# A change to a kernel

A Trainium2 kernel in raw Bass. Each change is traced through the code before it is run; then its result is given, and at the end why.

## The inputs

From the reference program:

~~~python
kernel_name = 'mk_macaron_d1_jaxref_r8_6294f9'
~~~

The reference program's inputs, by name, type and shape:

~~~text
L0_attn_u: float32 [2, 1024, 512]
L0_attn_Lambda_ri: float32 [64, 2]
L0_attn_p_ri: float32 [64, 2]
L0_attn_q_ri: float32 [64, 2]
L0_attn_Vc_ri: float32 [64, 64, 2]
L0_attn_Ct_ri: float32 [1, 64, 2]
L0_attn_Bp: float32 [64, 1]
L0_attn_D: float32 [1]
L0_attn_log_step: float32 [1]
L0_ffn_gate_q: int32 [1376, 512]
L0_ffn_gate_scale: float32 [1376]
L0_ffn_gate_A: float32 [512, 32]
L0_ffn_gate_B: float32 [32, 1376]
L0_ffn_up_q: int32 [1376, 512]
L0_ffn_up_scale: float32 [1376]
L0_ffn_up_A: float32 [512, 32]
L0_ffn_up_B: float32 [32, 1376]
L0_ffn_down_q: int32 [512, 1376]
L0_ffn_down_scale: float32 [512]
L0_ffn_down_A: float32 [1376, 32]
L0_ffn_down_B: float32 [32, 512]
~~~

## The kernel

This version passes the check below. Parts that the changes do not touch are left out, as marked.

~~~python
from contextlib import ExitStack
import concourse.bass as bass
from concourse import mybir
ALU = mybir.AluOpType
ACT = mybir.ActivationFunctionType
F32, F16, I32 = mybir.dt.float32, mybir.dt.float16, mybir.dt.int32
P = 128
Q_ZERO, Q_STEP, LR_SCALE, EPS = 7.5, 0.005, 0.02, 1e-5
Z_SCALE = 2.0 ** 11
A_SCALE = B_SCALE = 2.0 ** 8
P_SCALE = 2.0 ** 4
H_SCALE = 2.0 ** 2
CHUNKS = [(0, 2), (2, 5), (5, 8), (8, 11)]
def s4_macaron(nc, x_d, state_d, step_d, gq_d, uq_d, dq_d, scales_d, ds_d, a_d, b_d, da_d, db_d,
               omega_d, opk_d, tab_d, out_d):
    T, H = x_d.shape
    I = gq_d.shape[1]
    R = b_d.shape[0] // 4
    NS = state_d.shape[0]
    KH = H // P
    M = -(-I // P)
    LAST = I - (M - 1) * P
    SUBS = T // P
    TILES = T // 512
    TS = 4
    L = H
    rows = [P] * (M - 1) + [LAST]
    EVEN, ODD = (M + 1) // 2, M // 2
    x_v = x_d.rearrange("(s p) h -> p s h", p=P)
    out_v = out_d.rearrange("(s p) h -> p s h", p=P)
    def uses(n, m):
        return n * (EVEN if m % 2 == 0 else ODD) + m // 2
    with ExitStack() as ctx:
        def sb(name, shape, dt=F32):
# ... lines 35 to 41 stand in the diff
        DQ = (M + 1) // 2
# ... lines 43 to 51 stand in the diff
        scales = sb("scales", [P, 2, M])
        d_scale = sb("d_scale", [P, H])
# ... lines 54 to 59 stand in the diff
        veps = sb("veps", [P, TS, 1])
        rstd = sb("rstd", [P, TS, 1])
        minus_half = sb("minus_half", [P, SUBS])
        c_stats = sb("c_stats", [P, 6])
        c_meanvar = sb("c_meanvar", [P, 2])
        c_nmean = sb("c_nmean", [P, SUBS])
        c_bias = sb("c_bias", [P, SUBS])
        c_veps = sb("c_veps", [P, SUBS])
        c_rstd = sb("c_rstd", [P, SUBS])
        zs = sb("zs", [P, 2, H])
        z16 = sb("z16", [P, TS, 2, H], F16)
        p_stack = sb("p_stack", [P, 2, 2, 4, R], F16)
        ident = sb("ident", [P, P])
        ident16 = sb("ident16", [P, P], F16)
        state = sb("state", [NS, 9 + 2 * NS])
        lam, pv, lv, bp, vct = (state[:, 0:2], state[:, 2:4],
                                state[:, 4:8].rearrange("n (i c) -> n i c", i=2),
                                state[:, 8:9], state[:, 9:9 + 2 * NS].rearrange("n (c m) -> n c m", c=2))
        step_in = sb("step_in", [P, 2])
        nlam = sb("nlam", [NS, 2])
        a_step = sb("a_step", [NS, 3])
        rr = sb("rr", [NS, 2, 2])
        omega_im = sb("omega_im", [NS, L])
        w1 = sb("w1", [NS, 8])
        w2 = sb("w2", [NS, 8])
        vt = sb("vt", [NS, 2, 2])
# ... lines 86 to 89 left out
        ones = sb("ones", [1, P])
        k_max = sb("k_max", [1, 1])
        k_scale = sb("k_scale", [P, 2])
# ... lines 93 to 113 left out
        tg, tu, g32, u32, silu, h32 = parts(work, [(P, 2, 512)] * 6)
        b_raw, a_raw = parts(work, [(P, 2, I), (P, KH, 2 * R)])
        da_raw, db_raw = parts(hT, [(P, M, R), (P, H)], start=raw_at)
        den, dsq, res = parts(dq_raw, [(NS, 2, L), (NS, 2, L), (NS, 2, L)])
        tab, omega_re = parts(gq_raw, [(P, 2, KH, L), (NS, 2, L)])
        phase, ptmp, toep, dtmp, dsum, czT_low = parts(
# ... lines 120 to 122 left out
        cz16 = cz16.bitcast(F16).rearrange("p (j a h) -> p j a h", j=TS, a=2)
        czT = [t.bitcast(F16).rearrange("p (j a k t) -> p j a k t", j=TS, a=2, k=KH)
               for t in (czT_low, czT_high)]
        toep16 = toep16.bitcast(F16).rearrange("p (a m) -> p a m", a=2)
# ... lines 127 to 135 left out
        s_kin = sem("s4_inputs_loaded")
# ... lines 137 to 143 left out
        s_dcast = sem("down_cast")
# ... lines 145 to 149 left out
        s_dhi = sem("low_rank_down_hi_ready")
        s_dw = sem("low_rank_down_ready")
        s_k = sem("dve_s4_step")
        s_kp = sem("pool_s4_step")
# ... lines 154 to 159 stand in the diff
        s_phase = sem("s4_phase_ready")
        s_toep = sem("s4_toeplitz_mm")
        s_tcopy = sem("s4_toeplitz_copied")
        s_masked = sem("s4_toeplitz_masked")
        s_max = sem("s4_toeplitz_max")
        s_maxmm = sem("s4_max_everywhere")
        s_split = sem("s4_toeplitz_split")
        class Ffn:
            def __init__(self):
                def s(what):
                    return sem(f"ffn_{what}")
# ... lines 171 to 173 left out
                self.zs, self.zhi, self.z16 = s("zs"), s("z_hi"), s("z16")
                self.tp0, self.xT0 = s("first_x_transposed"), s("first_xT_ready")
                self.xT = [s(f"xT_sub{j}_ready") for j in range(4)]
# ... lines 177 to 183 stand in the diff
                self.d_mm, self.d_read = two("d_mm"), two("d_read")
                self.dl_mm, self.dsum, self.x_out = s("dl_mm"), s("dsum"), s("x_updated")
        f = Ffn()
        c_agg, c_var, c_rs, c_nb = (sem("conv_aggregated"), sem("conv_var"), sem("conv_rstd"),
                                    sem("conv_bias"))
        c_zs, c_zhi = sem("conv_zs"), sem("conv_z_hi")
        c_z16, c_z16_rest = sem("conv_first_z16"), sem("conv_other_z16")
# ... lines 191 to 197 stand in the diff
        def after(eng, semaphore, count):
            if not isinstance(count, int) or count > 0:
                eng.wait_ge(semaphore, count)
        def p_bank(n, j):
            return bank[4 + j % 3] if isinstance(n, int) and n == 0 else bank[1]
# ... lines 203 to 207 left out
        block = ctx.enter_context(nc.Block())
# ... lines 209 to 211 left out
        def _(sp):
# ... lines 213 to 224 left out
            sp.dma_start(da_raw, da_d).then_inc(s_lrd, 16)
            sp.dma_start(db_raw, db_d).then_inc(s_lrd, 16)
            sp.dma_start(d_scale[:, :], ds_d.partition_broadcast(P)).then_inc(s_lrd, 16)
            sp.dma_start(dq_raw[:, :, :],
                         dq_d[0:DQ * P, :].rearrange("(m p) h -> p m h", p=P)).then_inc(s_dq[0], 16)
            sp.dma_start(state[:, :], state_d).then_inc(s_kin, 16)
            sp.dma_start(omega_im[:, :], omega_d[2, :].partition_broadcast(NS)).then_inc(s_kin, 16)
            sp.dma_start(opk[:, :, :], opk_d).then_inc(s_kin, 16)
            sp.dma_start(X[:, 2 * TS:SUBS, :], x_v[:, 2 * TS:SUBS, :]).then_inc(s_xrest[1], 16)
            sp.wait_ge(s_dcast, DQ)
            sp.dma_start(dq_raw[:, 0:M - 1 - DQ, :],
                         dq_d[DQ * P:(M - 1) * P, :].rearrange("(m p) h -> p m h", p=P)).then_inc(s_dq[1], 16)
            sp.dma_start(dq_raw[0:LAST, M - 1 - DQ, :], dq_d[(M - 1) * P:I, :]).then_inc(s_dq[1], 16)
            sp.wait_ge(s_gcast, len(CHUNKS))
            sp.dma_start(tab, tab_d.rearrange("c (k p) m -> p c k m", p=P)).then_inc(s_tab, 16)
            sp.dma_start(omega_re, omega_d[0:2, :].partition_broadcast(NS)).then_inc(s_tab, 16)
            def transpose(n, what, j):
                cols = slice(j * P, (j + 1) * P)
                if what == "x":
                    sp.wait_ge(f.z16, n * TS + j + 1)
                    sp.sem_inc(s_released, 1)
                    sp.dma_start(xT[:, :, :, cols].rearrange("p a k t -> p (a k) t"),
                                 z16[:, j, :, :].rearrange("p a h -> p (a h)"), transpose=True)\
                        .then_inc(f.xT[j], 16)
                else:
                    sp.wait_ge(f.p_stack, n * TS + j + 1)
                    sp.sem_inc(s_released, 1)
                    sp.dma_start(PT[:, :, cols], p_stack[:, j % 2, :, :, :].rearrange("p g a r -> p (g a r)"),
                                 transpose=True).then_inc(f.PT[j % 2], 16)
            def transposes(n):
                sp.wait_ge(f.ul_mm, n * M)
# ... lines 256 to 277 left out
            with sp.Fori(0, SUBS) as s:
                sp.wait_ge(f.x_out, s + (SUBS + 1))
                sp.dma_start(out_v[:, bass.ds(s, 1), :], X[:, bass.ds(s, 1), :]).then_inc(s_out, 16)
            sp.wait_ge(s_out, 16 * SUBS)
        @block.gpsimd
        def _(pool):
            pool.memset(minus_half[:, :], -0.5).then_inc(s_const, 1)
            pool.memset(ones[:, :], 1.0).then_inc(s_const, 1)
            pool.memset(ident[:, :], 0.0).then_inc(s_const, 1)
            pool.memset(ident16[:, :], 0.0).then_inc(s_const, 1)
# ... lines 288 to 305 left out
            def link(ins):
                steps[0] += 1
                ins.then_inc(s_kp, 1)
                pool.wait_ge(s_kp, steps[0])
            def s4_norms_real():
                pool.wait_ge(s_kin, 48)
# ... lines 312 to 314 left out
                link(pool.tensor_scalar(a_step[:, 1:2], a_step[:, 0:1], 2.0, None, ALU.mult))
                link(pool.tensor_tensor(a_step[:, 2:3], nlam[:, 0:1], a_step[:, 1:2], ALU.subtract))
                pool.tensor_scalar(den[:, 0, :], omega_re[:, 0, :], a_step[:, 1:2], None, ALU.mult)
                pool.tensor_scalar(dsq[:, 0, :], omega_re[:, 1, :], nlam[:, 0:1], None, ALU.mult)
                link(pool.tensor_scalar(dsq[:, 1, :], omega_im[:, :], lam[:, 1:2], None, ALU.mult))
                link(pool.tensor_tensor(den[:, 0, :], den[:, 0, :], dsq[:, 0, :], ALU.add))
                link(pool.tensor_tensor(den[:, 0, :], den[:, 0, :], dsq[:, 1, :], ALU.add))
            def s4_norms_imag():
                pool.tensor_scalar(den[:, 1, :], omega_im[:, :], a_step[:, 2:3], None, ALU.mult)
                link(pool.tensor_scalar(dsq[:, 1, :], omega_re[:, 1, :], nlam[:, 1:2], None, ALU.mult))
                link(pool.tensor_tensor(den[:, 1, :], den[:, 1, :], dsq[:, 1, :], ALU.add))
                pool.tensor_tensor(dsq[:, 0, :], den[:, 0, :], den[:, 0, :], ALU.mult)
                link(pool.tensor_tensor(dsq[:, 1, :], den[:, 1, :], den[:, 1, :], ALU.mult))
# ... lines 328 to 332 left out
            pool.tensor_scalar(ub_w[:, :], b_raw[:, 1, :], B_SCALE, 0.0, ALU.mult, ALU.add).then_inc(s_bhi[1], 1)
            for c in range(1, len(CHUNKS)):
                cast_gate(c)
            for m in range(M):
                if m == DQ:
# ... lines 338 to 344 stand in the diff
            tile_rstds(1, range(3, TS))
            s4_norms_imag()
            with pool.Fori(2, TILES) as n:
# ... lines 348 to 355 left out
            def conv_low(i):
                b, j = i % 2, i % TS
                pool.wait_ge(c_zhi, i + 1)
                pool.tensor_tensor(cz16[:, j, 1, :], czs[:, b, :], cz16[:, j, 0, :], ALU.subtract)\
                    .then_inc(c_z16_rest, 1)
            conv_rstds(0, slice(0, SUBS - TS))
            pool.wait_ge(s_tcopy, 1)
            pool.affine_select(out=toep[:, 0:P], in_=toep[:, 0:P], compare_op=ALU.is_ge, fill=0.0, base=0,
                               pattern=[[1, P]], channel_multiplier=-1).then_inc(s_masked, 1)
            for i in range(TS, SUBS):
                conv_low(i)
                if i == 2 * TS - 1:
                    conv_rstds(1, slice(SUBS - TS, SUBS))
                if i - TS - 1 in LN_STEP:
                    q = LN_STEP[i - TS - 1]
                    ln_rstd(SUBS + q, q)
            with pool.Fori(TILES + 1, 2 * TILES) as n:
                tile_rstds(n)
        @block.scalar
        def _(act):
# ... lines 376 to 379 left out
            nc.scalar.activation(a_step[:, 0:1], step_in[0:NS, 0:1], ACT.Exp, scale=-1.0).then_inc(s_exp, 1)
            def p_high(n, j):
                act.wait_ge(f.p_mm, n * TS + j + 1)
                if isinstance(n, int) and n * TS + j < TS + 2:
                    after(act, f.p_t0, n * TS + j - 1)
                else:
                    act.wait_ge(f.PT[j % 2], (n - 1) * 32 + j // 2 * 16)
                for slot, part in ((0, 0), (3, 0), (2, 1)):
                    last = nc.scalar.activation(
                        p_stack[:, j % 2, :, slot, :],
                        p_bank(n, j)[:, part * 2 * R:(part + 1) * 2 * R].rearrange("p (g r) -> p g r", g=2),
                        ACT.Copy, scale=P_SCALE / (Z_SCALE * A_SCALE))
                last.then_inc(f.p_hi, 1)
            def p_out(j):
                act.wait_ge(f.p_t0, j + 1)
# ... lines 395 to 405 stand in the diff
                                     bank[bank_t][:, :].bitcast(F16).rearrange("p (a k t) -> p a k t", a=2, k=KH),
                                     ACT.Copy).then_inc(f.xT0, 1)
            def scaled(out, in_, g, m):
                return nc.scalar.activation(out, in_, ACT.Copy, scale=scales[0:rows[m], g, m:m + 1])
            def h_high(n, m):
                b, r = m % 2, rows[m]
                act.wait_ge(f.h[b], uses(n, m) + 1)
                nc.scalar.activation(hT[0:r, m, 0, :], h32[0:r, b, :], ACT.Copy, scale=H_SCALE)\
                    .then_inc(f.hhi[b], 1)
            def tile(n, more, s4=False):
                for m in range(M):
                    b, r, k = m % 2, rows[m], uses(n, m)
                    act.wait_ge(f.g_mm, n * M + m + 1)
                    after(act, f.g[b], k)
                    scaled(tg[0:r, b, :], bank[0][0:r, :], 0, m).then_inc(f.tg[b], 1)
                    if m:
                        h_high(n, m - 1)
                    act.wait_ge(f.u_mm, n * M + m + 1)
                    after(act, f.u[b], k)
                    scaled(tu[0:r, b, :], bank[1][0:r, :], 1, m).then_inc(f.tu[b], 1)
                    act.wait_ge(f.g[b], k + 1)
                    after(act, f.h[b], k)
                    nc.scalar.activation(silu[0:r, b, :], g32[0:r, b, :], ACT.Silu).then_inc(f.silu[b], 1)
# ... lines 429 to 442 stand in the diff
                act.wait_ge(c_nb, 1 + i // (SUBS - TS))
                if i >= 2:
                    wait_z16(act, i - 2)
                nc.scalar.activation(czs[:, b, :], X[:, i, :], ACT.Identity, bias=c_bias[:, i:i + 1],
                                     scale=c_rstd[:, i:i + 1]).then_inc(c_zs, 1)
                act.wait_ge(c_zs, i + 1)
                if i >= TS:
                    before = i - TS
                    act.wait_ge(c_zT[before % (2 * TS)], before // (2 * TS) * 16 + 16)
                nc.scalar.activation(cz16[:, j, 0, :], czs[:, b, :], ACT.Copy).then_inc(c_zhi, 1)
            def cast_up(c):
                act.wait_ge(s_q[c], 32)
                cols = slice(CHUNKS[c][0] * P, min(CHUNKS[c][1] * P, I))
                nc.scalar.activation(uw[:, :, cols], uq_raw[:, :, cols], ACT.Copy, bias=-Q_ZERO)\
# ... lines 457 to 461 left out
            nc.scalar.activation(gb_w[:, :], b_raw[:, 0, :], ACT.Copy, scale=B_SCALE).then_inc(s_bhi[0], 1)
# ... lines 463 to 484 left out
            with act.Fori(TILES + 1, 2 * TILES - 1) as n:
                tile(n, True)
            tile(2 * TILES - 1, False)
        @block.vector
        def _(dve):
# ... lines 490 to 497 left out
            def ln_apply(n, j, s):
                b, k = j % 2, n * TS + j
                after(dve, f.z16, k - 1)
                dve.wait_ge(f.rstd, k + 1)
                V.tensor_scalar(zs[:, b, :], at(s), meanvar[:, j, 0:1], rstd[:, j, :],
                                ALU.subtract, ALU.mult).then_inc(f.zs, 1)
                dve.wait_ge(f.zs, k + 1)
                if isinstance(n, int) and n == 1:
                    dve.wait_ge(f.tp0, j + 1)
                else:
                    after(dve, f.xT[j], (n - 1) * 16)
                V.tensor_copy(z16[:, j, 0, :], zs[:, b, :]).then_inc(f.zhi, 1)
                dve.wait_ge(f.zhi, k + 1)
                V.tensor_tensor(z16[:, j, 1, :], zs[:, b, :], z16[:, j, 0, :], ALU.subtract)\
                    .then_inc(f.z16, 1)
            def p_split(n, j):
                dve.wait_ge(f.p_hi, n * TS + j + 1)
                V.scalar_tensor_tensor(p_stack[:, j % 2, :, 1, :],
# ... lines 516 to 525 stand in the diff
                V.scalar_tensor_tensor(hT[0:r, m, 1, :], h32[0:r, b, :], H_SCALE, hT[0:r, m, 0, :],
                                       ALU.mult, ALU.subtract).then_inc(f.hlo[b], 1)
            def down_read(n, j):
# ... lines 529 to 535 stand in the diff
                s = k - base * TS
# ... lines 537 to 543 stand in the diff
                if base == 0:
                    dve.drain()
                    V.bn_stats(c_stats[:, :], at(s))
                    dve.drain()
                    V.bn_aggr(c_meanvar[:, :], c_stats[:, :]).then_inc(c_agg, 1)
                    dve.wait_ge(c_agg, s + 1)
                    V.tensor_scalar(c_nmean[:, bass.ds(s, 1)], c_meanvar[:, 0:1], -1.0, None, ALU.mult)
                    V.tensor_scalar(c_veps[:, bass.ds(s, 1)], c_meanvar[:, 1:2], EPS, 1.0 / Z_SCALE ** 2,
                                    ALU.add, ALU.mult).then_inc(c_var, 1)
            def tile(n, base, more, s4=False):
                c = LR_SCALE / (P_SCALE * B_SCALE)
                k0 = (n + 1) * TS
                x0 = k0 - base * TS
                for m in range(M):
                    b, r, k = m % 2, rows[m], uses(n, m)
                    dve.wait_ge(f.tg[b], k + 1)
                    dve.wait_ge(f.gl_mm, n * M + m + 1)
                    after(dve, f.silu[b], k)
                    V.scalar_tensor_tensor(g32[0:r, b, :], bank[2][0:r, :], c, tg[0:r, b, :],
# ... lines 563 to 565 left out
                    if isinstance(n, int) and n == 0 and m == 1:
                        dve.wait_ge(s_xrest[0], 16)
                    if isinstance(n, int) and n == 0 and m == 2:
                        down_b()
                    if isinstance(n, int) and n == 0 and m == 4:
                        down_a()
                    dve.wait_ge(f.tu[b], k + 1)
                    dve.wait_ge(f.ul_mm, n * M + m + 1)
                    after(dve, f.h[b], k)
                    V.scalar_tensor_tensor(u32[0:r, b, :], bank[3][0:r, :], c, tu[0:r, b, :],
# ... lines 576 to 578 left out
                    after(dve, f.hlo[b], k)
                    V.tensor_tensor(h32[0:r, b, :], silu[0:r, b, :], u32[0:r, b, :], ALU.mult)\
                        .then_inc(f.h[b], 1)
                    if more and m in (1, 3, 6, 8):
                        j = (1, 3, 6, 8).index(m)
                        ln_stats(k0 + j, j, x0 + j)
                    if more and m in (5, 7):
                        j = (5, 7).index(m)
                        ln_apply(n + 1, j, x0 + j)
                    if s4:
# ... lines 589 to 595 left out
                            s4_roots()
                        if m in (6, 8):
                            s4_phase(m - 6, m - 4)
                h_low(n, M - 1)
# ... lines 600 to 630 stand in the diff
                dve.wait_ge(s_ahi, 1)
                V.scalar_tensor_tensor(a_w[:, :, 2 * R:4 * R], a_raw, A_SCALE, a_w[:, :, 0:2 * R],
                                       ALU.mult, ALU.subtract).then_inc(s_aw, 1)
            def low_rank_b(g):
                w, last = (gb_w, ub_w)[g], slice(3 * R, 4 * R)
                dve.wait_ge(s_bhi[g], 1)
                V.scalar_tensor_tensor(w[last, :], b_raw[last, g, :], B_SCALE, w[last, :],
                                       ALU.mult, ALU.subtract).then_inc(s_bw, 1)
            def down_b():
                dve.wait_ge(s_lrd, 48)
                last = slice(3 * R, 4 * R)
                V.tensor_scalar(d_scale[:, :], d_scale[:, :], 0.5 * Q_STEP / H_SCALE, None, ALU.mult)
                V.tensor_scalar(db_w[:, :], db_raw, B_SCALE, None, ALU.mult).then_inc(s_dhi, 1)
                dve.wait_ge(s_dhi, 1)
# ... lines 645 to 655 stand in the diff
                steps[0] += 1
                ins.then_inc(s_k, 1)
                dve.wait_ge(s_k, steps[0])
# ... lines 659 to 665 stand in the diff
                    V.tensor_scalar(vt[:, 0, :], rr[:, 1, :], li, None, ALU.mult)
                    link(V.tensor_scalar(vt[:, 1, :], rr[:, 0, :], li, None, ALU.mult))
                    V.scalar_tensor_tensor(w1[:, 2 * i:2 * i + 2], rr[:, 0, :], lr, vt[:, 0, :],
                                           ALU.mult, ALU.add)
                    link(V.scalar_tensor_tensor(w1[:, 4 + 2 * i:6 + 2 * i], rr[:, 1, :], lr, vt[:, 1, :],
                                                ALU.mult, ALU.subtract))
                V.tensor_scalar(w2[:, 0:4], w1[:, 4:8], -1.0, None, ALU.mult)
                V.tensor_copy(w2[:, 4:8], w1[:, 0:4])
            def s4_inverse(half):
                dve.wait_ge(s_den, 1)
                cols = slice(half * L // 2, (half + 1) * L // 2)
# ... lines 677 to 682 left out
            def product(o, ar, ai, br, bi):
# ... lines 684 to 686 left out
                link(V.tensor_tensor(cw[:, 15, :], ai, br, ALU.mult))
                V.tensor_tensor(cw[:, o, :], cw[:, 12, :], cw[:, 13, :], ALU.subtract)
                link(V.tensor_tensor(cw[:, o + 1, :], cw[:, 14, :], cw[:, 15, :], ALU.add))
            def s4_sums():
                dve.wait_ge(s_cauchy, 1)
                link(V.tensor_copy(cs[:, :, :], bank[5][:, 0:8 * KH].rearrange("p (k c) -> p k c", c=8)))
# ... lines 693 to 695 left out
                link(V.tensor_scalar(cw[:, 4, :], cw[:, 4, :], 1.0, None, ALU.add))
            def s4_roots():
# ... lines 698 to 700 left out
                link(V.reciprocal(cw[:, 7, :], cw[:, 6, :]))
                V.tensor_tensor(cw[:, 8, :], cw[:, 4, :], cw[:, 7, :], ALU.mult)
                link(V.scalar_tensor_tensor(cw[:, 9, :], cw[:, 5, :], -1.0, cw[:, 7, :],
                                            ALU.mult, ALU.mult))
                product(10, cw[:, 2, :], cw[:, 3, :], cw[:, 8, :], cw[:, 9, :])
                V.tensor_tensor(cw[:, 0, :], cs[:, :, 0], cw[:, 10, :], ALU.subtract)
                link(V.tensor_tensor(cw[:, 1, :], cs[:, :, 4], cw[:, 11, :], ALU.subtract))
                link(V.tensor_scalar(cw[:, 2:4, :], cw[:, 0:2, :], 2.0 / (L * Z_SCALE), None, ALU.mult))
            def s4_phase(k0, k1):
                dve.wait_ge(s_tab, 32)
                for k in range(k0, k1):
                    at_r, at_i = cw[:, 2, k:k + 1], cw[:, 3, k:k + 1]
                    cos, sin = tab[:, 0, k, 0:P], tab[:, 1, k, 0:P]
                    V.tensor_scalar(ptmp[:, 0, :], sin, at_i, None, ALU.mult)
                    link(V.tensor_scalar(ptmp[:, 1, :], cos, at_i, None, ALU.mult))
                    V.scalar_tensor_tensor(phase[:, 0, k, :], cos, at_r, ptmp[:, 0, :], ALU.mult, ALU.add)
                    link(V.scalar_tensor_tensor(phase[:, 1, k, :], sin, at_r, ptmp[:, 1, :],
                                                ALU.mult, ALU.subtract))
# ... lines 719 to 721 left out
            def s4_diagonal():
# ... lines 723 to 725 left out
                V.scalar_tensor_tensor(toep[:, 0:P], ident[:, :], d_col[:, :], toep[:, 0:P],
                                       ALU.mult, ALU.add).then_inc(s_masked, 1)
            def s4_maximum():
                dve.wait_ge(s_masked, 2)
                V.tensor_reduce(k_max[:, :], toep[0:1, :], mybir.AxisListType.X, ALU.max,
# ... lines 731 to 737 stand in the diff
                V.tensor_tensor(toep16[:, 1, :], toep[:, :], toep16[:, 0, :], ALU.subtract).then_inc(s_split, 1)
            def conv_low(i):
                b, j = i % 2, i % TS
                dve.wait_ge(c_zhi, i + 1)
                V.tensor_tensor(cz16[:, j, 1, :], czs[:, b, :], cz16[:, j, 0, :], ALU.subtract)\
                    .then_inc(c_z16, 1)
            def conv_add(i):
                j = i % TS
                dve.wait_ge(c_mm[j], i // TS + 1)
                V.scalar_tensor_tensor(X[:, i, :], c_bank[j][:, :], k_scale[:, 0:1], X[:, i, :],
                                       ALU.mult, ALU.add).then_inc(c_out[j], 1)
# ... lines 749 to 755 left out
            p_split(0, 0)
            low_rank_b(0)
            p_split(0, 1)
# ... lines 759 to 761 left out
            p_split(0, 2)
            p_split(0, 3)
# ... lines 764 to 766 left out
            with dve.Fori(1, TILES - 1) as n:
                tile(n, 0, True)
            tile(TILES - 1, 0, False, s4=True)
            for i in range(SUBS):
                if i in LN_STEP:
                    q = LN_STEP[i]
                    dve.wait_ge(c_out[q], 1)
# ... lines 774 to 779 left out
            for j in range(TS):
                dve.wait_ge(c_out[j], SUBS // TS)
            tile(TILES, TILES, True)
            with dve.Fori(TILES + 1, 2 * TILES - 1) as n:
                tile(n, TILES, True)
            tile(2 * TILES - 1, TILES, False)
        @block.tensor
        def _(pe):
            mm = nc.tensor.matmul
            def x_transpose(j, k, bank_t):
                pe.wait_ge(f.z16, k + 1)
                after(pe, f.xT0, k - 1)
                dst = bank[bank_t][:, :].bitcast(F16).rearrange("p (a k t) -> p a k t", a=2, k=KH)
                for a in range(2):
                    for c in range(KH):
                        last = nc.tensor.transpose(dst[:, a, c, :], z16[:, j, a, c * P:(c + 1) * P],
                                                   ident16[:, :])
                last.then_inc(f.tp0, 1)
            def p_product(n, j):
                if isinstance(n, int) and n == 0:
                    pe.wait_ge(f.xT0, j + 1)
                else:
                    pe.wait_ge(f.xT[j], n * 16)
                if not (isinstance(n, int) and n == 0 and j < 3):
                    pe.wait_ge(f.p_stack, j - 2 if isinstance(n, int) and n == 0 else n * TS + j)
                for c in range(KH):
                    for a in range(2):
                        last = mm(p_bank(n, j)[:, 0:4 * R], xT[:, a, c, j * P:(j + 1) * P], a_w[:, c, :],
                                  start=(c == 0 and a == 0), stop=(c == KH - 1 and a == 1))
                last.then_inc(f.p_mm, 1)
            def p_transpose(j):
                pe.wait_ge(f.p_stack, j + 1)
                after(pe, f.PT0, j)
                for g in range(2):
# ... lines 814 to 851 stand in the diff
                    before = uses(n, m - 1) + 1 if m else n * EVEN
                    cols = slice(m * P, m * P + r)
                    def product(g):
                        w, dst, done = ((gw, bank[0], f.g_mm), (uw, bank[1], f.u_mm))[g]
# ... lines 856 to 861 stand in the diff
                            for a in range(2):
                                last = mm(dst[0:r, :], w[:, c, cols], xT[:, a, c, :],
                                          start=(c == 0 and a == 0), stop=(c == KH - 1 and a == 1))
                        last.then_inc(done, 1)
                    def low_rank(g):
                        w, dst, done = ((gb_w, bank[2], f.gl_mm), (ub_w, bank[3], f.ul_mm))[g]
                        after(pe, (f.g, f.u)[g][pb], before)
                        if m == 0 and g == 0:
                            if isinstance(n, int) and n == 0:
                                pe.wait_ge(f.PT0, TS)
                            else:
                                for b in range(2):
# ... lines 874 to 882 stand in the diff
                    if not started:
                        product(0)
                    if not late:
# ... lines 886 to 889 left out
                        low_rank(0)
                    low_rank(1)
                    if s4 and m == 2:
# ... lines 893 to 929 stand in the diff
                    last = mm(bank[5][:, cols], res[:, 1, k * P:(k + 1) * P], w2[:, :], start=False, stop=True)
                last.then_inc(s_cauchy, 1)
            def toeplitz(n):
# ... lines 933 to 950 stand in the diff
                        last = mm(c_bank[j][:, c * P:L], czT[i // TS % 2][:, j, a, c, :],
                                  toep16[:, t, 0:L - c * P],
                                  start=(c == 0 and a == 0 and t == 0), stop=(c == KH - 1 and t == 1))
                last.then_inc(c_mm[j], 1)
            pe.wait_ge(s_ident, 2)
            def first_products(j):
                pe.wait_ge(f.xT0, j + 1)
                cols = slice(j * P, (j + 1) * P)
                for g, w in enumerate((gw, uw)):
                    pe.wait_ge((s_gcast, s_ucast)[g], 1)
                    for c in range(KH):
                        for a in range(2):
                            last = mm(bank[g][:, cols], w[:, c, 0:P], xT[:, a, c, cols],
                                      start=(c == 0 and a == 0), stop=(c == KH - 1 and a == 1))
                    if j == TS - 1:
                        last.then_inc((f.g_mm, f.u_mm)[g], 1)
# ... lines 967 to 973 left out
            p_product(0, 0)
            p_product(0, 1)
            p_transpose(0)
            first_products(2)
            p_product(0, 2)
            p_transpose(1)
            p_product(0, 3)
# ... lines 981 to 997 left out
def kernel(**inputs):
# ... lines 999 to 1003 left out
    H = a["L0_attn_u"].shape[-1]
    I = a["L0_ffn_gate_q"].shape[0]
    M = -(-I // P)
# ... lines 1007 to 1021 left out
    tab = _np.stack([_np.cos(angle), _np.sin(angle)]).astype(_np.float32)
# ... lines 1023 to 1046 left out
~~~

## The check

Each version is built for the chip and then run in the instruction-level simulator with its race detector on. The run must end, and the outputs must be finite and agree with the reference within bounds. A version can fail by a data race, a semaphore race, a deadlock, NaN or inf, wrong values, a read of memory that it has not written, or a refusal by the build. The simulator fills memory that was never written with NaN and refuses most reads of bytes that still belong to an earlier tile.

## Change 1, to the kernel above

~~~diff
--- before.py
+++ after.py
@@ -35,7 +35,9 @@
             return ctx.enter_context(nc.sbuf_tensor(name, shape, dt))
         def sem(name):
             return ctx.enter_context(nc.semaphore(name))
-        bank = [ctx.enter_context(nc.psum_tensor(f"bank{i}", [P, 512], F32)) for i in range(8)]
+        bank = [ctx.enter_context(nc.psum_tensor(f"bank{i}", [P, 512], F32)) for i in range(4)]
+        down_acc = [ctx.enter_context(nc.psum_tensor(f"down_acc{b}", [P, 2, 512], F32)) for b in range(2)]
+        bank += [down_acc[b][:, h, :] for b in range(2) for h in range(2)]
         X = sb("X", [P, SUBS, H])
         gq_raw = sb("gq_raw", [P, KH, I], I32)
         uq_raw = sb("uq_raw", [P, KH, I], I32)
@@ -43,9 +45,10 @@
         dq_raw = sb("dq_raw", [P, DQ, H], I32)
         gw = sb("gw", [P, KH, I], F16)
         uw = sb("uw", [P, KH, I], F16)
-        dw = sb("dw", [P, M, H], F16)
+        HH = H // 2
+        HALF = HH + 2 * R
+        dw = sb("dw", [P, M, 2, HALF], F16)
         a_w = sb("a_w", [P, KH, 4 * R], F16)
-        da_w = sb("da_w", [P, M, 4, R], F16)
         gb_w = sb("gb_w", [P, I], F16)
         ub_w = sb("ub_w", [P, I], F16)
         db_w = sb("db_w", [P, H], F16)
@@ -54,6 +57,7 @@
         xT = sb("xT", [P, 2, KH, 512], F16)
         PT = sb("PT", [P, 2, 512], F16)
         PdT = sb("PdT", [P, 512], F16)
+        pd_stack = sb("pd_stack", [P, 2, 4, R], F16)
         hT = sb("hT", [P, M, 2, 512], F16)
         stats = sb("stats", [P, 6])
         meanvar = sb("meanvar", [P, TS, 2])
@@ -154,6 +158,7 @@
         s_den = sem("s4_norms_ready")
         s_inverse = sem("s4_inverses_ready")
         s_bmm = sem("s4_b_mm")
+        s_bread = sem("s4_b_copied")
         s_exp = sem("s4_step_exp")
         s_res = sem("s4_resolvents_ready")
         s_cauchy = sem("s4_cauchy_mm")
@@ -177,7 +182,8 @@
                 self.p_mm, self.p_hi, self.p_stack = s("p_mm"), s("p_hi"), s("p_stack")
                 self.p_t0, self.PT0 = s("first_p_transposed"), s("first_PT_ready")
                 self.PT = two("PT_ready")
-                self.pd_mm, self.pd_hi, self.pd_out = s("pd_mm"), s("pd_hi"), s("pd_ready")
+                self.pd_mm, self.pd_hi, self.pd_stack = s("pd_mm"), s("pd_hi"), s("pd_stack")
+                self.pd_t, self.pd_out = s("pd_transposed"), s("PdT_ready")
                 self.g_mm, self.gl_mm, self.u_mm, self.ul_mm = s("g_mm"), s("gl_mm"), s("u_mm"), s("ul_mm")
                 self.tg, self.tu, self.g, self.u = two("tg"), two("tu"), two("g"), two("u")
                 self.silu, self.h, self.hhi, self.hlo = two("silu"), two("h"), two("hhi"), two("hlo")
@@ -191,7 +197,7 @@
         c_zT = [sem(f"conv_zT_{j}_ready") for j in range(2 * TS)]
         c_mm = [sem(f"conv_mm_{j}") for j in range(TS)]
         c_out = [sem(f"conv_out_{j}") for j in range(TS)]
-        c_bank = [bank[4], bank[5], bank[2], bank[3]]
+        c_bank = bank[4:8]
         AHEAD = TS + 2
         LN_STEP = {TS - 1 + 2 * q: q for q in range(TS)}
         P_STEP = {2 * TS + 2 * q: q for q in range(TS)}
@@ -338,7 +344,8 @@
                     tile_rstds(1, range(0, 2))
                 if m in (0, DQ):
                     pool.wait_ge(s_dq[m // DQ], 16 if m == 0 else 32)
-                pool.tensor_scalar(dw[0:rows[m], m, :], dq_raw[0:rows[m], m % DQ, :], -Q_ZERO, 1.0,
+                pool.tensor_scalar(dw[0:rows[m], m, :, 0:HH],
+                                   dq_raw[0:rows[m], m % DQ, :].rearrange("p (c h) -> p c h", c=2), -Q_ZERO, 1.0,
                                    ALU.add, ALU.mult).then_inc(s_dcast, 1)
             tile_rstds(1, range(2, 3))
             s4_norms_real()
@@ -395,11 +402,19 @@
                 nc.scalar.activation(PT[:, :, j * P:(j + 1) * P],
                                      bank[7][:, 0:P].bitcast(F16).rearrange("p (a t) -> p a t", a=2),
                                      ACT.Copy).then_inc(f.PT0, 1)
-            def pd_high(n):
-                act.wait_ge(f.pd_mm, n + 1)
-                after(act, f.dl_mm, n * TS)
-                nc.scalar.activation(PdT[:, :], bank[0][:, :], ACT.Copy,
-                                     scale=1.0 / (H_SCALE * A_SCALE)).then_inc(f.pd_hi, 1)
+            def pd_high(n, j):
+                k = n * TS + j
+                act.wait_ge(f.pd_mm, k + 1)
+                after(act, f.pd_t, k - 1)
+                for slot, col in ((0, 0), (3, 0), (2, R)):
+                    last = nc.scalar.activation(pd_stack[:, j % 2, slot, :], down_acc[j % 2][:, 0, HH + col:HH + col + R],
+                                                ACT.Copy, scale=1.0 / (H_SCALE * A_SCALE))
+                last.then_inc(f.pd_hi, 1)
+            def pd_copy(n, j):
+                act.wait_ge(f.pd_t, n * TS + j + 1)
+                after(act, f.dl_mm, n * TS + j)
+                nc.scalar.activation(PdT[:, j * P:(j + 1) * P], bank[3][:, 0:P // 2].bitcast(F16), ACT.Copy)\
+                    .then_inc(f.pd_out, 1)
             def x_out(j, k, bank_t):
                 act.wait_ge(f.tp0, k + 1)
                 nc.scalar.activation(xT[:, :, :, j * P:(j + 1) * P],
@@ -429,14 +444,19 @@
                     if isinstance(n, int) and n == 0 and m in (0, 2, 4):
                         cast_up(1 + m // 2)
                 h_high(n, M - 1)
-                pd_high(n)
-                if more:
-                    for j in range(TS):
+                for j in range(TS):
+                    pd_high(n, j)
+                    pd_copy(n, j)
+                    if more:
                         p_high(n + 1, j)
+                    if s4 and j == 1:
+                        act.wait_ge(s_toep, 1)
+                        nc.scalar.activation(toep[:, :], bank[0][:, :], ACT.Copy).then_inc(s_tcopy, 1)
+                    if s4 and j == 2:
+                        for i in range(2):
+                            conv_norm(i)
                 if s4:
-                    act.wait_ge(s_toep, 1)
-                    nc.scalar.activation(toep[:, :], bank[2][:, :], ACT.Copy).then_inc(s_tcopy, 1)
-                    for i in range(AHEAD):
+                    for i in range(2, AHEAD):
                         conv_norm(i)
             def conv_norm(i):
                 b, j = i % 2, i % TS
@@ -516,10 +536,11 @@
                                        p_bank(n, j)[:, 0:2 * R].rearrange("p (g r) -> p g r", g=2),
                                        P_SCALE / (Z_SCALE * A_SCALE), p_stack[:, j % 2, :, 0, :],
                                        ALU.mult, ALU.subtract).then_inc(f.p_stack, 1)
-            def pd_split(n):
-                dve.wait_ge(f.pd_hi, n + 1)
-                V.scalar_tensor_tensor(PdT[R:2 * R, :], bank[0][R:2 * R, :], 1.0 / (H_SCALE * A_SCALE),
-                                       PdT[R:2 * R, :], ALU.mult, ALU.subtract).then_inc(f.pd_out, 1)
+            def pd_split(n, j):
+                dve.wait_ge(f.pd_hi, n * TS + j + 1)
+                V.scalar_tensor_tensor(pd_stack[:, j % 2, 1, :], down_acc[j % 2][:, 0, HH:HH + R],
+                                       1.0 / (H_SCALE * A_SCALE), pd_stack[:, j % 2, 0, :],
+                                       ALU.mult, ALU.subtract).then_inc(f.pd_stack, 1)
             def h_low(n, m):
                 b, r = m % 2, rows[m]
                 dve.wait_ge(f.hhi[b], uses(n, m) + 1)
@@ -529,7 +550,8 @@
                 b, k = j % 2, n * TS + j
                 dve.wait_ge(f.d_mm[b], n * 2 + j // 2 + 1)
                 after(dve, f.dsum, k - 1)
-                V.tensor_tensor(dtmp[:, b, :], bank[4 + b][:, :], d_scale[:, :], ALU.mult)\
+                V.tensor_tensor(dtmp[:, b, :].rearrange("p (c h) -> p c h", c=2), down_acc[b][:, :, 0:HH],
+                                d_scale[:, :].rearrange("p (c h) -> p c h", c=2), ALU.mult)\
                     .then_inc(f.d_read[b], 1)
             def down_add(n, j, base):
                 b, k = j % 2, n * TS + j
@@ -537,7 +559,7 @@
                 dve.wait_ge(f.dl_mm, k + 1)
                 after(dve, f.x_out, k)
                 dve.wait_ge(f.d_read[b], n * 2 + j // 2 + 1)
-                V.scalar_tensor_tensor(dsum[:, :], bank[6][:, :], 0.5 * LR_SCALE / B_SCALE,
+                V.scalar_tensor_tensor(dsum[:, :], bank[2][:, :], 0.5 * LR_SCALE / B_SCALE,
                                        dtmp[:, b, :], ALU.mult, ALU.add).then_inc(f.dsum, 1)
                 dve.wait_ge(f.dsum, k + 1)
                 V.tensor_tensor(at(s), at(s), dsum[:, :], ALU.add).then_inc(f.x_out, 1)
@@ -600,31 +622,31 @@
                 if more:
                     for j in (2, 3):
                         ln_apply(n + 1, j, x0 + j)
-                pd_split(n)
-                if more:
-                    p_split(n + 1, 0)
-                    p_split(n + 1, 1)
-                down_read(n, 0)
-                if more:
-                    p_split(n + 1, 2)
-                down_add(n, 0, base)
-                if more:
-                    p_split(n + 1, 3)
-                down_read(n, 1)
-                down_add(n, 1, base)
+                for j in (0, 1):
+                    pd_split(n, j)
+                    if more:
+                        p_split(n + 1, j)
+                    down_read(n, j)
+                    down_add(n, j, base)
                 if s4:
                     s4_diagonal()
                     s4_maximum()
-                    for i in range(TS):
-                        conv_low(i)
-                        if i == 1:
-                            s4_split()
                 if isinstance(n, int) and n == 0:
                     s4_vectors()
                     s4_inverse(0)
                 for j in (2, 3):
+                    pd_split(n, j)
+                    if more:
+                        p_split(n + 1, j)
                     down_read(n, j)
                     down_add(n, j, base)
+                    if s4 and j == 2:
+                        s4_split()
+                        conv_low(0)
+                        conv_low(1)
+                if s4:
+                    conv_low(2)
+                    conv_low(3)
             def low_rank_a():
                 dve.wait_ge(s_lr, 16)
                 V.tensor_scalar(a_w[:, :, 0:2 * R], a_raw, A_SCALE, None, ALU.mult).then_inc(s_ahi, 1)
@@ -645,11 +667,9 @@
                 V.scalar_tensor_tensor(db_w[last, :], db_raw[last, :], B_SCALE, db_w[last, :],
                                        ALU.mult, ALU.subtract)
             def down_a():
-                for slot in (0, 1, 3):
-                    hi = V.tensor_scalar(da_w[:, :, slot, :], da_raw, A_SCALE, None, ALU.mult)
-                hi.then_inc(s_dhi, 1)
+                V.tensor_scalar(dw[:, :, 0, HH:HH + R], da_raw, A_SCALE, None, ALU.mult).then_inc(s_dhi, 1)
                 dve.wait_ge(s_dhi, 2)
-                V.scalar_tensor_tensor(da_w[:, :, 2, :], da_raw, A_SCALE, da_w[:, :, 0, :],
+                V.scalar_tensor_tensor(dw[:, :, 0, HH + R:HALF], da_raw, A_SCALE, dw[:, :, 0, HH:HH + R],
                                        ALU.mult, ALU.subtract).then_inc(s_dw, 1)
             steps = [0]
             def link(ins):
@@ -659,7 +679,7 @@
             def s4_vectors():
                 dve.wait_ge(s_kin, 48)
                 dve.wait_ge(s_bmm, 1)
-                V.tensor_copy(rr[:, :, 0], bank[7][0:NS, 0:2])
+                V.tensor_copy(rr[:, :, 0], bank[0][0:NS, 0:2]).then_inc(s_bread, 1)
                 link(V.tensor_copy(rr[:, :, 1], pv))
                 for i in range(2):
                     lr, li = lv[:, i, 0:1], lv[:, i, 1:2]
@@ -731,7 +751,7 @@
                                 apply_absolute_value=True).then_inc(s_max, 1)
             def s4_split():
                 dve.wait_ge(s_maxmm, 1)
-                link(V.tensor_scalar(k_scale[:, 0:1], bank[3][:, 0:1], 1e-30, 2.0 ** -13, ALU.max, ALU.mult))
+                link(V.tensor_scalar(k_scale[:, 0:1], bank[1][:, 0:1], 1e-30, 2.0 ** -13, ALU.max, ALU.mult))
                 link(V.reciprocal(k_scale[:, 1:2], k_scale[:, 0:1]))
                 link(V.tensor_scalar(toep[:, :], toep[:, :], k_scale[:, 1:2], None, ALU.mult))
                 link(V.tensor_copy(toep16[:, 0, :], toep[:, :]))
@@ -814,38 +834,37 @@
                     last = nc.tensor.transpose(bank[7][:, g * P // 2:(g + 1) * P // 2].bitcast(F16),
                                                p_stack[:, j % 2, g, :, :].rearrange("p a r -> p (a r)"), ident16[:, :])
                 last.then_inc(f.p_t0, 1)
-            def pd_product(n, half):
-                if half == 0:
-                    pe.wait_ge(f.tg[(M - 1) % 2], uses(n, M - 1) + 1)
-                    pe.wait_ge(f.hlo[0], uses(n, M - 3) + 1)
-                    pe.wait_ge(f.hlo[1], uses(n, M - 4) + 1)
-                for m in (range(0, DQ), range(DQ, M))[half]:
-                    if m >= M - 2:
-                        pe.wait_ge(f.hlo[m % 2], uses(n, m) + 1)
+            def h_ready(n, m):
+                if m in (0, 1):
+                    pe.wait_ge(f.hlo[m], uses(n, M - 3 - m) + 1)
+                if m >= M - 2:
+                    pe.wait_ge(f.hlo[m % 2], uses(n, m) + 1)
+            def down_pass(n, j, c, blocks):
+                b, width = j % 2, (HALF, HH)[c]
+                if c == 0 and blocks[0] == 0:
+                    after(pe, f.d_read[b], n * 2 + j // 2)
+                for m in blocks:
+                    if j == 0 and c == 0:
+                        h_ready(n, m)
+                        if isinstance(n, int) and n == 0:
+                            pe.wait_ge(s_dcast, m + 1)
                     for a in range(2):
-                        last = mm(bank[0][:, :], da_w[0:rows[m], m, :, :].rearrange("p a r -> p (a r)"),
-                                  hT[0:rows[m], m, a, :], start=(m == 0 and a == 0),
+                        last = mm(down_acc[b][:, c, 0:width], hT[0:rows[m], m, a, j * P:(j + 1) * P],
+                                  dw[0:rows[m], m, c, 0:width], start=(m == 0 and a == 0),
                                   stop=(m == M - 1 and a == 1))
-                if half:
-                    last.then_inc(f.pd_mm, 1)
+                if blocks[-1] == M - 1:
+                    last.then_inc((f.pd_mm, f.d_mm[b])[c], 1)
+            def pd_transpose(n, j):
+                pe.wait_ge(f.pd_stack, n * TS + j + 1)
+                after(pe, f.pd_out, n * TS + j)
+                nc.tensor.transpose(bank[3][:, 0:P // 2].bitcast(F16),
+                                    pd_stack[:, j % 2, :, :].rearrange("p a r -> p (a r)"), ident16[:, :])\
+                    .then_inc(f.pd_t, 1)
             def down_low(n, j):
-                pe.wait_ge(f.pd_out, n + 1)
+                pe.wait_ge(f.pd_out, n * TS + j + 1)
                 after(pe, f.dsum, n * TS + j)
-                mm(bank[6][:, :], PdT[:, j * P:(j + 1) * P], db_w[:, :], start=True, stop=True)\
+                mm(bank[2][:, :], PdT[:, j * P:(j + 1) * P], db_w[:, :], start=True, stop=True)\
                     .then_inc(f.dl_mm, 1)
-            def down_half(n, j, half):
-                b = j % 2
-                if half == 0:
-                    after(pe, f.d_read[b], n * 2 + j // 2)
-                for m in (range(0, DQ), range(DQ, M))[half]:
-                    if j == 0 and isinstance(n, int) and n == 0:
-                        pe.wait_ge(s_dcast, m + 1)
-                    for a in range(2):
-                        last = mm(bank[4 + b][:, :], hT[0:rows[m], m, a, j * P:(j + 1) * P],
-                                  dw[0:rows[m], m, :], start=(m == 0 and a == 0),
-                                  stop=(m == M - 1 and a == 1))
-                if half:
-                    last.then_inc(f.d_mm[b], 1)
             def tile(n, more, s4=False, first=False):
                 for m in range(M):
                     r, pb = rows[m], (m - 1) % 2 if m else (M - 1) % 2
@@ -856,6 +875,8 @@
                         after(pe, (f.tg, f.tu)[g][pb], before)
                         if m == 0 and g == 1:
                             pe.wait_ge(f.p_stack, n * TS + TS)
+                        if m == 0 and g == 0 and not (isinstance(n, int) and n == 0):
+                            pe.wait_ge(s_bread, 1)
                         if isinstance(n, int) and n == 0:
                             pe.wait_ge((s_gcast, s_ucast)[g], 1 + sum(m >= m1 for _, m1 in CHUNKS))
                         for c in range(KH):
@@ -874,9 +895,8 @@
                                     pe.wait_ge(f.PT[b], n * 32)
                         if isinstance(n, int) and n == 0 and m == 0:
                             pe.wait_ge(s_bw, g + 1)
-                        if first and m == 0 and n != 0:
-                            for out_read in c_out:
-                                pe.wait_ge(out_read, SUBS // TS)
+                        if m == 0 and g == 0:
+                            after(pe, f.dsum, n * TS)
                         mm(dst[0:r, :], w[:, cols], PT[:, g, :], start=True, stop=True).then_inc(done, 1)
                     late = first and m == 0
                     started = late and n == 0
@@ -893,37 +913,32 @@
                         cauchy(n)
                 if isinstance(n, int) and n == 0:
                     pe.wait_ge(s_dw, 1)
-                    pe.wait_ge(s_kin, 48)
-                    for c in range(2):
-                        last = mm(bank[7][0:NS, c:c + 1], vct[:, c, :], bp, start=True, stop=True)
-                    last.then_inc(s_bmm, 1)
-                pd_product(n, 0)
-                pd_product(n, 1)
-                if more:
-                    p_product(n + 1, 0)
-                down_half(n, 0, 0)
-                if more:
-                    p_product(n + 1, 1)
-                down_half(n, 0, 1)
-                down_low(n, 0)
-                down_half(n, 1, 0)
-                if more:
-                    p_product(n + 1, 2)
-                if s4:
-                    toeplitz(n)
-                down_half(n, 1, 1)
-                down_low(n, 1)
-                if more:
-                    p_product(n + 1, 3)
-                for j in (2, 3):
-                    down_half(n, j, 0)
-                    down_half(n, j, 1)
-                    down_low(n, j)
+                if first and n != 0:
+                    for out_read in c_out:
+                        pe.wait_ge(out_read, SUBS // TS)
+                EARLY = range(0, M - 2)
+                LATE = range(M - 2, M)
+                for j in range(TS):
+                    down_pass(n, j, 0, EARLY)
+                    down_pass(n, j, 0, LATE)
+                    if more:
+                        p_product(n + 1, j)
+                    if j == 0 and isinstance(n, int) and n == 0:
+                        pe.wait_ge(s_kin, 48)
+                        for c in range(2):
+                            last = mm(bank[0][0:NS, c:c + 1], vct[:, c, :], bp, start=True, stop=True)
+                        last.then_inc(s_bmm, 1)
+                    if s4 and j == 1:
+                        toeplitz(n)
+                    down_pass(n, j, 1, EARLY)
                     if s4 and j == 2:
                         toeplitz_max()
+                    pd_transpose(n, j)
+                    down_pass(n, j, 1, LATE)
+                    down_low(n, j)
             def cauchy(n):
                 pe.wait_ge(s_res, 1)
-                pe.wait_ge(f.d_read[1], n * 2)
+                pe.wait_ge(f.d_read[0], n * 2)
                 for k in range(KH):
                     cols = slice(8 * k, 8 * k + 8)
                     mm(bank[5][:, cols], res[:, 0, k * P:(k + 1) * P], w1[:, :], start=True, stop=False)
@@ -933,18 +948,18 @@
                 pe.wait_ge(s_phase, 1)
                 for k in range(KH):
                     for c in range(2):
-                        last = mm(bank[2][:, :], phase[:, c, k, :], tab[:, c, k, :],
+                        last = mm(bank[0][:, :], phase[:, c, k, :], tab[:, c, k, :],
                                   start=(k == 0 and c == 0), stop=(k == KH - 1 and c == 1))
                 last.then_inc(s_toep, 1)
             def toeplitz_max():
                 pe.wait_ge(s_const, 4)
                 pe.wait_ge(s_max, 1)
-                mm(bank[3][:, 0:1], ones[:, :], k_max[:, :], start=True, stop=True).then_inc(s_maxmm, 1)
+                mm(bank[1][:, 0:1], ones[:, :], k_max[:, :], start=True, stop=True).then_inc(s_maxmm, 1)
             def conv_product(i):
                 j = i % TS
                 pe.wait_ge(c_zT[i % (2 * TS)], i // (2 * TS) * 16 + 16)
-                if i < 2:
-                    pe.wait_ge(f.d_read[i], 2 * TILES)
+                if i < TS:
+                    pe.wait_ge(f.d_read[i // 2], 2 * TILES)
                 after(pe, c_out[j], i // TS)
                 for c in range(KH):
                     for a, t in (0, 0), (1, 0), (0, 1):
~~~

### Trace

1. The diff in order.
 - PSUM: `bank` 0–3 stay single. `down_acc[b]` is `[P, 2, 512]`, so banks 4,5 are `down_acc[0]` and banks 6,7 are `down_acc[1]`.
 - SBUF: `dw` becomes `[P, M, 2, HALF]`, `da_w` goes, `pd_stack` comes.
 - Semaphores: `s_bread`, `pd_stack` and `pd_t` are new.
 - `c_bank` is banks 4–7.
 - Pool casts into `dw[..., 0:HH]`.
 - ACT: `pd_high(n, j)` and a new `pd_copy`; `toep` copied from bank 0; two `conv_norm` calls move to j == 2.
 - DVE: `pd_split` per j; `down_read` over two banks; low-rank read from bank 2; tail reordered; `down_a` writes into `dw`; `s4_vectors` reads bank 0; `s4_split` reads bank 1.
 - PE: `down_pass`, `pd_transpose`, bank moves, new waits and a new tail.

2. Sizes. `L = H` and a bank is 512 wide; `4 * R` fills a 128-row stack, so R = 32, HH = 256 and HALF = 320. `CHUNKS` ends at 11, so M = 11. `dw` takes 11·2·320·2 = 14080 B; formerly `dw` 11264 plus `da_w` 2816 = 14080 B. Only `pd_stack` grows SBUF, by 2·4·32·2 = 512 B. Several allocations are left out, so the total cannot be formed. Each matmul output is 320 or 256 fp32 wide, inside one 2 KiB bank.

3. Are all read bytes of `dw` written? Pass c = 0 reads columns 0:320: Pool writes 0:256, and `down_a` writes 256:288 and 288:320. Pass c = 1 reads 0:256 only, so the unwritten 256:320 of half 1 is never touched. `pe.wait_ge(s_dw, 1)` covers the DVE part and `pe.wait_ge(s_dcast, m + 1)` the Pool part, in tile 0 at j = 0, c = 0; later passes follow on PE.

4. Is `hT` ready? `h_ready(n, 0)` waits `hlo[0]` at `uses(n, 8) + 1`, and m = 1 waits `hlo[1]` at `uses(n, 7) + 1`. Blocks 9 and 10 wait on their own counts. EARLY is 0..8, LATE is 9, 10. `hlo` for block 10 also implies that the last readers of banks 0–3 (`tg`, `tu`, `g`, `u`) have finished, which replaces the dropped `f.tg` wait.

5. Do the two accumulation groups upset each other? c = 0 is complete before c = 1 starts, and they lie in different banks. The Trainium skill's PSUM page says `first_mm` clears one 2 KiB bank on the quadrants written, so neither half clears the other's bits. The intervening transpose goes to bank 3 and `p_product` to bank 1.

6. Accumulator reuse. `down_pass(n, j, 0, EARLY)` waits `d_read[b] >= n*2 + j//2`. For n = 1: j = 0 waits 2, j = 2 waits 3. `down_read` reads both halves, and on DVE it follows `pd_split`, which itself waited on ACT's `pd_hi`. So every reader of `down_acc[b]` is finished. While ACT reads half 0, PE is writing half 1: another bank. DVE takes one PSUM input, and the advanced-details page allows one instruction to read several banks.

7. `pd_stack` slots. At k = 2, `after(act, f.pd_t, 1)` protects slot 0 from transpose 0; at k = 5 it waits 4, which covers k = 3. ACT writes slots 0, 3, 2 and DVE slot 1 before `f.pd_stack`, so the transpose reads no hole. The order hi, residual, da-low, hi fits `db_w`, whose last group is the low part. Values match the removed scheme.

8. Bank 3 and `PdT`. `pd_transpose` waits `pd_out` at n·TS + j; `down_low(n, 3)` waits n·TS + 4, so ACT has left bank 3 before the next tile's low-rank write. The output is 64 fp32 words viewed as 128 F16, unit step and even, so the transpose pairing rule is met. `PdT` column block j is rewritten only after `dl_mm >= n*TS + j`, past the same block's use in tile n−1.

9. Bank 2. `down_low` waits `dsum`; the next tile's `low_rank(0)` waits `f.dsum` at n·TS. Covered on both sides.

10. Bank 0. The tile 0 `bp` product is read by DVE, which increments `s_bread`; every later tile's first `product(0)` waits for it. The Toeplitz product comes at j == 1 after the last `tg` read, and ACT signals `s_tcopy`. Bank 1's maximum is read by `s4_split` after `s_maxmm`; the final tile has `more` false, so no `p_product` meets it there. Later `p_product` use comes at conv step 8 or after; the wait on `s_split` stands in left-out lines, though `conv_add(i)` needs `k_scale` and DVE has run `s4_split` before it in any case.

11. Does the tail deadlock? Ordinary trip, j = 0: PE pass 0, `p_product`, pass 1 EARLY, `pd_transpose`. ACT: `pd_high`, `pd_copy`, `p_high`. DVE: `pd_split`, `p_split`, `down_read`. The transpose needs `pd_split`, which needs only `pd_high`; `p_split` needs `p_high` after `pd_copy`, after the transpose. `down_low` needs `pd_copy`. No cycle. At j = 1 `p_product` waits for `p_stack` one higher, given by that `p_split`.

12. Final s4 tile. PE at j = 1 issues `toeplitz`; ACT copies after `pd_copy(1)`; Pool masks; DVE runs diagonal and maximum after `down_add(1)`; PE at j = 2 waits `s_max`, whose chain needs only j ≤ 1 work. `s4_split` follows `down_add(2)`, and `toeplitz_max` precedes `down_low(2)`. `conv_low(0)` and `(1)` need `conv_norm(0)` and `(1)`, issued by ACT after `pd_copy(2)`. `conv_norm(2)` waits for z16 of 0, already produced before `pd_split(3)`. `conv_norm(5)` needs `conv_low(3)`, issued at the end. It runs through.

13. Could earlier conv writes hit aliased bytes? The region lines are left out. Here the first `conv_norm` follows `pd_copy(2)`; before, it followed `toeplitz` during j = 1, so it moved later, not earlier.

14. Cauchy and conv banks. `cauchy` writes bank 5, now in `down_acc[0]`, and waits `d_read[0] >= n*2`: right index. `s4_sums` reads it on DVE ahead of `h_low(n, 10)`, which LATE awaits before any c = 1 write. `conv_product(i)` for i = 0..3 waits `d_read[i // 2]`, matching banks 4,5 and 6,7. Down work in tile `TILES` waits for all `c_out` under `first and n != 0`.

15. First-tile use of banks 4–7 for transposes and p: `pe.wait_ge(f.PT0, TS)` in `low_rank` follows all p reads and bank 7's copies, ahead of any `down_pass`.

16. Weighing. No fault was found. The riskiest new access is the bank 5 share between `cauchy` and pass c = 1, closed by `pe.wait_ge(f.d_read[0], n * 2)` and the `hlo` wait. What remains open is the 512 B of SBUF and the unseen lines. The forecast is a pass.

Verdict before the run: it passes the check (chance of passing: 83 in 100).

### Result

The version passed the check. It also gave the right result on a Trainium2 chip.

## Why change 1 passed

A near version failed with a data race:

~~~text
PsumBankConflict: PSUM bank conflict (core 0): PE WRITE(bank0) and the earlier Activation READ(bank0) both use PSUM bank 0, partitions 0-31, and nothing orders them: the earlier instruction is Activation instruction #69 and engine PE is only synchronized with Activation instructions through #67.
Prior Instruction I-609 : ACT Activation wait:S[ffn_g_0]>=5 out=[dt.float32@work_set:[[6144, 96], [1, 512]]] in=[dt.float32@bank0_set:[[512, 96], [1, 512]], 0, dt.float32@scales_set+10:[[22, 96], [1, 1]], 0] func=ActivationFunctionType.Copy  update:S[ffn_tg_0]++1
[cut]
~~~

From that version to this one (the hunks that bear on the fault; 3 others are left out):

~~~diff
--- before.py
+++ after.py
@@ -908,8 +914,4 @@
                 if isinstance(n, int) and n == 0:
                     pe.wait_ge(s_dw, 1)
-                    pe.wait_ge(s_kin, 48)
-                    for c in range(2):
-                        last = mm(bank[0][0:NS, c:c + 1], vct[:, c, :], bp, start=True, stop=True)
-                    last.then_inc(s_bmm, 1)
                 if first and n != 0:
                     for out_read in c_out:
@@ -922,12 +924,17 @@
                     if more:
                         p_product(n + 1, j)
+                    if j == 0 and isinstance(n, int) and n == 0:
+                        pe.wait_ge(s_kin, 48)
+                        for c in range(2):
+                            last = mm(bank[0][0:NS, c:c + 1], vct[:, c, :], bp, start=True, stop=True)
+                        last.then_inc(s_bmm, 1)
                     if s4 and j == 1:
                         toeplitz(n)
                     down_pass(n, j, 1, EARLY)
+                    if s4 and j == 2:
+                        toeplitz_max()
                     pd_transpose(n, j)
                     down_pass(n, j, 1, LATE)
                     down_low(n, j)
-                    if s4 and j == 2:
-                        toeplitz_max()
             def cauchy(n):
                 pe.wait_ge(s_res, 1)
~~~

The easiest place to break was the tiny `bp` product of tile 0, moved from `bank[7]` to `bank[0]`, a bank that ACT still reads at the end of the block loop.

The near version issued it right after `pe.wait_ge(s_dw, 1)` and `pe.wait_ge(s_kin, 48)`. Neither follows the last gate read. The message names the pair's bank: a PE write to bank0 against an ACT Copy of 96 rows, waiting `S[ffn_g_0]>=5`, updating `ffn_tg_0`. That is `scaled(tg...)` for block 10, since `uses(0, 10)` is 5. PE had synchronized only through ACT #67, and the read is #69.

Here the product stands after `down_pass(n, j, 0, LATE)` at j = 0. There `h_ready` executes `pe.wait_ge(f.hlo[m % 2], uses(n, m) + 1)` for m = 10. That count comes from `h_low`, after `h_high`, after h, silu and g of block 10, and g waited on `tg`. So the read has finished before the write.

On the other side `s_bread` holds later tiles' first `product(0)` until DVE has copied the result. The rule, that two engines must not touch one bank and quadrant unordered, is in the message and the Trainium skill's PSUM page.

The trace in hindsight. Step 4 decided it: "`hlo` for block 10 also implies that the last readers of banks 0–3" have finished. Step 10 closed the reader side with `s_bread`, but did not tie the `bp` write to that wait, and step 16 ranked the bank 5 share riskiest instead.



Step 14 rested on the unprinted call of `s4_sums` and on the unprinted call that passes `first` for tile `TILES`; steps 10 and 13 also leaned on left-out lines. The result settles the 512 B of SBUF left open in step 2: the build found room. It also shows that the tested run met no conflict in those unprinted places.

To carry over. When a small matmul is moved into a PSUM bank that another engine drains, find the PE wait before it that implies that bank's last read, and the wait that guards the next overwrite. Waits that do not follow that last read, such as `s_dw` and `s_kin`, do not order it.
